# A change to a kernel

A Trainium2 kernel in raw Bass. Each change is traced through the code before it is run; then its result is given, and at the end why.

## The inputs

From the reference program:

~~~python
kernel_name = 'mk_adaln_d1_jaxref_r8_9a4510'
~~~

The reference program's inputs, by name, type and shape:

~~~text
L0_attn_x: float32 [8, 512, 128]
L0_attn_norm_w: float32 [128]
L0_attn_Wq: float32 [64, 128]
L0_attn_Wk: float32 [64, 128]
L0_attn_Wv: float32 [64, 128]
L0_attn_wi_w: float32 [1, 128]
L0_attn_wi_b: float32 [1]
L0_attn_wf_w: float32 [1, 128]
L0_attn_wf_b: float32 [1]
L0_attn_Wo: float32 [64, 128]
L0_attn_bo: float32 [64]
L0_attn_Wout: float32 [128, 64]
L0_ffn_Wr: float32 [128, 8]
L0_ffn_br: float32 [8]
L0_ffn_W1: float32 [8, 128, 256]
L0_ffn_b1: float32 [8, 256]
L0_ffn_W2: float32 [8, 256, 128]
L0_ffn_b2: float32 [8, 128]
L0_c: float32 [8, 128]
L0_wmod: float32 [128, 768]
~~~

## The kernel

This version passes the check below. Parts that the changes do not touch are left out, as marked.

~~~python
import concourse.bass as bass
from concourse import mybir
from contextlib import ExitStack
def adaln_mlstm_moe_kernel(
    nc: bass.Bass,
    x_in: bass.AP,
    norm_w: bass.AP,
    Wq: bass.AP,
    Wk: bass.AP,
    Wv: bass.AP,
    wi_w: bass.AP,
    wi_b: bass.AP,
    wf_w: bass.AP,
    wf_b: bass.AP,
    Wo: bass.AP,
    bo: bass.AP,
    Wout: bass.AP,
    Wr: bass.AP,
    br: bass.AP,
    W1: bass.AP,
    b1: bass.AP,
    W2: bass.AP,
# ... lines 23 to 26 left out
):
# ... lines 28 to 30 left out
    ALU = mybir.AluOpType
    ACT = mybir.ActivationFunctionType
    P = 128
    B, T, D = x_in.shape
    DH = Wq.shape[0]
    E = Wr.shape[1]
    FF = W1.shape[2]
    NT = T // P
    NU = FF // P
    N = E * NU
    LAG = 3
    NMOD = wmod.shape[1] // D
    LN_EPS, RMS_EPS = 1e-5, 1e-6
    SCALE = float(DH) ** -0.5
    FAR = 1e30
    NZ = DH + 2
    NS = DH + 1
    LO = 32
    GK = LO + E
    R_C, R_B1, R_WI, R_WF, R_NORM, R_END = 0, B, B + E * NU, B + E * NU + 1, B + E * NU + 2, B + E * NU + 3
    WIDTH = [T - P * j for j in range(NT)]
    START = [sum(WIDTH[:j]) for j in range(NT)]
    NW = sum(WIDTH)
    CONSTS = 8 + E
    POOL_STEPS = (1, 11, 12, 13, 14, 15)
    ctx = ExitStack()
    with ctx:
        def sb(name, shape, dt=fp32):
            return ctx.enter_context(nc.sbuf_tensor(name, shape, dt))
        def sem(name):
            return ctx.enter_context(nc.semaphore(name))
        ident = sb("ident", [P, P])
        ones = sb("ones", [P, P])
        tri = sb("tri", [P, P])
        far = sb("far", [P, P])
# ... lines 66 to 78 left out
        wr_sb = sb("wr_sb", [D, E])
# ... lines 80 to 103 left out
        gateT = sb("gateT", [GK, B * T], fp32r)
# ... lines 105 to 113 left out
        rms = sb("rms", [P, NT])
        rms2 = sb("rms2", [P, NT])
        rms_inv = sb("rms_inv", [P, NT])
        qT = sb("qT", [DH, T])
        kT = sb("kT", [DH, T])
        zg = sb("zg", [P, NT, 2])
        vs = sb("vs", [P, NT, NS])
        zo = sb("zo", [P, NT, DH])
        th = sb("th", [P, NT, DH])
        a_col = sb("a_col", [P, NT])
        m_row = sb("m_row", [1, T])
        mb = sb("mb", [P, NT, P])
        ew = sb("ew", [P, NW])
# ... lines 127 to 131 left out
        h2T = sb("h2T", [D, T])
        lg = sb("lg", [P, NT, E])
# ... lines 134 to 141 left out
        gates = sb("gates", [P, NT, E])
# ... lines 143 to 148 left out
        bank = [ctx.enter_context(nc.psum_tensor(f"bank{k}", [P, 512], fp32)) for k in range(8)]
        up_bank, gate_bank, y_bank = bank[0:2], bank[2:4], bank[4]
        bA, bB, bC = bank[5], bank[6], bank[7]
# ... lines 152 to 186 left out
        s_xn = [sem(f"s_xn{k}") for k in range(2)]
        s_xT = sem("s_xT")
# ... lines 189 to 193 left out
        s_mse = sem("s_mse")
        s_rms = sem("s_rms")
        s_rms2 = sem("s_rms2")
        s_ob = sem("s_ob")
        s_vz = sem("s_vz")
        s_z = sem("s_z")
        s_v = sem("s_v")
        s_zo = sem("s_zo")
        s_th = sem("s_th")
        s_F = sem("s_F")
        s_a = sem("s_a")
        s_aT = sem("s_aT")
        s_M = sem("s_M")
        s_Mb = sem("s_Mb")
        s_mask = sem("s_mask")
        s_E = sem("s_E")
        s_S = sem("s_S")
        s_P = sem("s_P")
# ... lines 212 to 220 left out
        s_h2 = sem("s_h2")
        s_h2hi = sem("s_h2hi")
        s_h2lo = sem("s_h2lo")
        s_lgp = sem("s_lgp")
        s_lg = sem("s_lg")
# ... lines 226 to 233 left out
        s_gates = sem("s_gates")
        s_gT = sem("s_gT")
        s_ghi = sem("s_ghi")
        s_glo = sem("s_glo")
# ... lines 238 to 240 left out
        s_hg = sem("s_hg")
# ... lines 242 to 251 left out
        out_v = out.rearrange("b (j p) d -> b p j d", p=P)
        def row(ap, b):
            return ap[:, bass.ds(b * T, T)]
        def bcast(ap, n):
            return ap.unsqueeze(2).to_broadcast([ap.shape[0], ap.shape[1], n])
        def wait_apart(eng, of, value):
            value = eng.to_reg(value)
            eng.wait_ge(s_const, CONSTS)
            eng.wait_ge(of, value)
        def los(n, by_pool):
            return sum(1 for m in range(n + 1) if (m % N in POOL_STEPS) == by_pool)
        def last_turns(body):
            body(B - 3, True, True, False, lambda n: True)
            body(B - 2, True, False, False, lambda n: True)
            body(B - 1, False, False, False, lambda n: n < N)
        @block.sync
        def _(sp):
            def load_x(b, n, of):
                sp.dma_start(x_all[:, b * T:(b + n) * T].rearrange("p (j d) -> p j d", j=n * NT),
                             x_v[b:b + n].rearrange("b p j d -> p b j d").rearrange("p b j d -> p (b j) d")).then_inc(of, 16)
# ... lines 272 to 276 left out
            load_x(1, 1, s_x_row1)
            sp.dma_start(wr_sb[:, :], Wr).then_inc(s_bc, 16)
            sp.dma_start(zb_bc[:, 0:1], wi_b.partition_broadcast(P)).then_inc(s_bc, 16)
            sp.dma_start(zb_bc[:, 1:2], wf_b.partition_broadcast(P)).then_inc(s_bc, 16)
# ... lines 281 to 285 left out
            sp.dma_start(b2_raw[0:E, :], b2).then_inc(s_b2, 16)
            sp.dma_start(b2_raw[LO:LO + E, :], b2).then_inc(s_b2, 16)
            load_x(2, B - 2, s_x_rest)
            with sp.Fori(0, B) as b:
                sp.wait_ge(s_o, b + 1)
                sp.dma_start(out_v[bass.ds(b, 1)].rearrange("b p j d -> p (b j) d"),
                             row(x_all, b).rearrange("p (j d) -> p j d", j=NT)).then_inc(s_out, 16)
            sp.wait_ge(s_out, 16 * B)
        @block.gpsimd
        def _(pool):
            g = nc.gpsimd
            g.memset(ident[:, :], 0.0).then_inc(s_pool, 1)
            g.memset(tri[:, :], 1.0).then_inc(s_pool, 1)
            g.memset(far[:, :], 0.0).then_inc(s_pool, 1)
            g.memset(sel, 0.0).then_inc(s_pool, 1)
            g.memset(minus_half[:, :], -0.5).then_inc(s_const, 1)
            pool.wait_ge(s_pool, 4)
            g.affine_select(out=ident[:, :], in_=ident[:, :], compare_op=ALU.not_equal, fill=1.0, base=0,
                            pattern=[[-1, P]], channel_multiplier=1).then_inc(s_const, 1)
            g.memset(ones[:, :], 1.0).then_inc(s_const, 1)
            g.memset(mean_col[:, :], 1.0 / D).then_inc(s_const, 1)
            g.memset(neg_row[:, :], -3e38).then_inc(s_const, 1)
# ... lines 308 to 313 left out
            g.affine_select(out=sel, in_=sel, compare_op=ALU.not_equal, fill=1.0, base=0,
                            pattern=[[-1, E], [0, P]], channel_multiplier=1).then_inc(s_pool, 1)
            pool.wait_ge(s_pool, 5)
            g.affine_select(out=sel, in_=sel, compare_op=ALU.not_equal, fill=1.0, base=-LO,
                            pattern=[[-1, E], [0, P]], channel_multiplier=1).then_inc(s_const, 1)
            pool.wait_ge(s_const, CONSTS)
            def norm(k, b):
                wait_apart(pool, s_mv[k], b + 1)
                g.tensor_scalar(var_eps[k][:, :], mv[k][:, :, 1], LN_EPS, None, ALU.add).then_inc(s_ve[k], 1)
                g.tensor_tensor(xc[k][:, :, :], row(x_all, b).rearrange("p (j d) -> p j d", j=NT),
                                bcast(mv[k][:, :, 0], D), ALU.subtract).then_inc(s_xc[k], 1)
                pool.wait_ge(s_ve[k], b + 1)
                g.tensor_tensor(rstd[k][:, :], var_eps[k][:, :], minus_half[:, :], ALU.pow).then_inc(s_rs[k], 1)
                pool.wait_ge(s_xc[k], b + 1)
                wait_apart(pool, s_rs[k], b + 1)
                g.tensor_tensor(xn[k][:, :, :], xc[k][:, :, :], bcast(rstd[k][:, :], D), ALU.mult).then_inc(s_xn[k], 1)
            def body(b, end, start, ahead, live):
                m1, m2 = b + 1, b + 2
                for t in range(LAG, N + LAG):
                    if t == 7 and end:
                        norm(1, m1)
                    if t == 8 and start:
                        pool.wait_ge(s_mse, m2 + 1)
                        g.tensor_tensor(rms[:, :], ms_eps[:, :], minus_half[:, :], ALU.pow).then_inc(s_rms, 1)
                    if t == 9 and ahead:
                        norm(0, b + 3)
                    if t == 10 and end:
                        pool.wait_ge(s_h2, m1 + 1)
                        pool.wait_ge(s_h2hi, m1 + 1)
                        g.tensor_tensor(row(h2_lo, m1), h2T[:, :], row(h2_hi, m1).bitcast(fp32), ALU.subtract).then_inc(s_h2lo, 1)
                    if live(t - 1) and (t - 1) % N in POOL_STEPS:
                        k = (t - 1) % 4
                        pool.wait_ge(s_hghi, b * N + t)
                        g.tensor_tensor(hg_lo[k][:, :], hg[k][:, :], hg_hi[k][:, :].bitcast(fp32), ALU.subtract).then_inc(s_lo_pool, 1)
            norm(0, 0)
            body(-2, False, True, True, lambda n: False)
            g.memset(gateT[:, :].bitcast(fp32), 0.0).then_inc(s_sel, 1)
            pool.wait_ge(s_whi, 1)
            g.tensor_tensor(w1_lo[:, :, :], w1_raw[:, :, :], w1_hi[:, :, :].bitcast(fp32), ALU.subtract).then_inc(s_wlo, 1)
            pool.wait_ge(s_whi, 2)
            g.tensor_tensor(w2_lo[:, :, :, :], w2_raw[:, :, :, :], w2_hi[:, :, :, :].bitcast(fp32), ALU.subtract).then_inc(s_wlo, 1)
            body(-1, True, True, True, lambda n: n >= N)
            with pool.Fori(0, B - 3) as b:
                body(b, True, True, True, lambda n: True)
            last_turns(body)
        @block.scalar
        def _(act):
            a = nc.scalar
            act.dma_start(small_rows[R_WF:R_NORM, :], wf_w).then_inc(s_small, 16)
            act.dma_start(small_rows[R_NORM:R_END, :], norm_w.rearrange("(a n) -> a n", a=1)).then_inc(s_small, 16)
            act.dma_start(qk_raw[0:DH, :], Wq).then_inc(s_wqkvo, 16)
            act.dma_start(qk_raw[DH:2 * DH, :], Wk).then_inc(s_wqkvo, 16)
            act.dma_start(vo_raw[0:DH, :], Wv).then_inc(s_wqkvo, 16)
            act.dma_start(vo_raw[DH:2 * DH, :], Wo).then_inc(s_wqkvo, 16)
            act.dma_start(wout_raw[:, :], Wout).then_inc(s_wqkvo, 16)
            act.wait_ge(s_cols, 1)
            a.activation(tanh_c[:, :], cols[:, R_C:R_C + B], ACT.Tanh, scale=0.5).then_inc(s_tanhc, 1)
            act.wait_ge(s_mods, 1)
            def weights(p, j):
                last = a.activation(ew[:, START[j]:START[j] + P], mb[:, j, :], ACT.Exp, bias=a_col[:, j:j + 1], scale=-1.0)
                if j < NT - 1:
                    last = a.activation(ew[:, START[j] + P:START[j] + WIDTH[j]], bB[:, P * (j + 1):T],
                                        ACT.Exp, bias=a_col[:, j:j + 1], scale=-1.0)
                last.then_inc(s_E, 1)
            def body(b, end, start, ahead, live, weights_hi=False):
                m1, m2 = b + 1, b + 2
                for t in range(LAG, N + LAG):
                    if t == N and end:
                        act.wait_ge(s_gT, m1 + 1)
                        a.activation(row(gateT, m1)[0:E, :], gate_bank[0][0:E, :], ACT.Copy).then_inc(s_ghi, 1)
                    if live(t):
                        n = t % N
                        act.wait_ge(s_up, b * N + (t + 1))
                        a.activation(hid[n % 4][:, :], up_bank[n % 2][:, :], ACT.Relu,
                                     bias=cols[:, R_B1 + n:R_B1 + n + 1]).then_inc(s_hid, 1)
                    if live(t - 1):
                        k = (t - 1) % 4
                        act.wait_ge(s_hg, b * N + t)
                        a.activation(hg_hi[k][:, :], hg[k][:, :], ACT.Copy).then_inc(s_hghi, 1)
                    if t == 4 and end:
                        act.wait_ge(s_hhT, m1 + 1)
                        a.activation(hhT[:, :], bB[0:DH, :], ACT.Copy).then_inc(s_hhc, 1)
                    if t == 5 and start:
                        act.wait_ge(s_xT, m2 + 1)
                        a.activation(hT[:, :], bA[:, :], ACT.Identity, bias=mods[:, 0, bass.ds(m2, 1)],
                                     scale=mods[:, 1, bass.ds(m2, 1)]).then_inc(s_hT, 1)
                    if t == 6 and start:
                        a.activation(sq[:, :], bA[:, :], ACT.Square, bias=mods[:, 0, bass.ds(m2, 1)],
                                     scale=mods[:, 1, bass.ds(m2, 1)]).then_inc(s_sq, 1)
                    if t == 7 and start:
                        act.wait_ge(s_qk, m2 + 1)
                        a.activation(qT[:, :], bB[0:DH, :], ACT.Copy)
                        a.activation(kT[:, :], bB[DH:2 * DH, :], ACT.Copy).then_inc(s_qkT, 1)
                        if weights_hi:
                            act.wait_ge(s_w1, 16)
                            a.activation(w1_hi[:, :, :], w1_raw[:, :, :], ACT.Copy).then_inc(s_whi, 1)
                            act.wait_ge(s_w2, 16)
                            a.activation(w2_hi[:, :, :, :], w2_raw[:, :, :, :], ACT.Copy).then_inc(s_whi, 1)
                    if t == 9 and end:
                        act.wait_ge(s_x2T, m1 + 1)
                        sh, sc = mods[:, 3, bass.ds(m1, 1)], mods[:, 4, bass.ds(m1, 1)]
                        a.activation(h2T[:, :], bC[:, :], ACT.Identity, bias=sh, scale=sc).then_inc(s_h2, 1)
                        a.activation(row(h2_hi, m1), bC[:, :], ACT.Identity, bias=sh, scale=sc).then_inc(s_h2hi, 1)
                    if t == 10 and start:
                        act.wait_ge(s_zo, m2 + 1)
                        a.activation(th[:, :, :], zo[:, :, :], ACT.Tanh, scale=0.5).then_inc(s_th, 1)
                    if t == 12 and end:
                        act.wait_ge(s_td, m1 + 1)
                        a.activation(top_e2[:, :], top_d[:, :], ACT.Exp).then_inc(s_te, 1)
                    if start and t in (14, 15, 16):
                        if t == 14:
                            act.wait_ge(s_mask, m2 + 1)
                        weights(m2, t - 14)
                        if t == 16:
                            weights(m2, 3)
                if live(N - 1):
                    act.wait_ge(s_dn, b * N + N)
                    a.activation(y_sb[:, :], y_bank[:, :], ACT.Copy, scale=mods[:, 5, bass.ds(b, 1)]).then_inc(s_ysb, 1)
            body(-2, False, True, True, lambda n: False, weights_hi=True)
            body(-1, True, True, True, lambda n: n >= N)
            with act.Fori(0, B - 3) as b:
                body(b, True, True, True, lambda n: True)
            last_turns(body)
        @block.vector
        def _(dve):
            v = nc.vector
            def norm_stats(k, b):
                for j in range(NT):
                    last = v.bn_stats(stats[k][:, j, :], x_all[:, bass.ds(b * T + j * P, P)])
                last.then_inc(s_st[k], 1)
            def norm_aggr(k, b):
                wait_apart(dve, s_st[k], b + 1)
                for j in range(NT):
                    last = v.bn_aggr(mv[k][:, j, :], stats[k][:, j, :])
                last.then_inc(s_mv[k], 1)
            dve.wait_ge(s_colsT, 1)
            v.tensor_copy(cols[:, :], bank[0][:, 0:R_END]).then_inc(s_cols, 1)
            dve.wait_ge(s_tanhc, 1)
            v.scalar_tensor_tensor(silu_c[:, :], tanh_c[:, :], 1.0, cols[:, R_C:R_C + B], ALU.add, ALU.mult).then_inc(s_silu, 1)
            dve.wait_ge(s_x0, 16)
            norm_stats(0, 0)
# ... lines 455 to 478 left out
            v.tensor_tensor(mods[:, 2, :], sign_g[:, 0, :], mag_g[:, 0, :], ALU.mult)
            v.tensor_tensor(mods[:, 5, :], sign_g[:, 1, :], mag_g[:, 1, :], ALU.mult).then_inc(s_dve0, 1)
            dve.wait_ge(s_const, CONSTS)
            v.tensor_copy(sel_r[:, :, :], sel).then_inc(s_sel, 1)
            def row_diag():
                dve.wait_ge(s_dve0, 3)
                v.tensor_tensor(diag_ga[:, :, :], ident[:, :].unsqueeze(1).to_broadcast([P, B, D]),
                                bcast(mods[:, 2, :], D), ALU.mult).then_inc(s_diag, 1)
            def row_weights():
                dve.wait_ge(s_gab, 1)
                for n in range(2):
                    v.scalar_tensor_tensor(wout_ga[:, 4 * n:4 * n + 4, :],
                                           bank[n][0:DH, :].rearrange("p (b d) -> p b d", b=4), 0.5,
                                           woutT[:, :].unsqueeze(1).to_broadcast([DH, 4, D]),
                                           ALU.mult, ALU.mult).then_inc(s_wga, 1)
            def b2_parts():
                v.memset(b2_hi[:, :].bitcast(fp32), 0.0)
                v.memset(b2_lo[:, :].bitcast(fp32), 0.0).then_inc(s_b2z, 1)
                dve.wait_ge(s_b2z, 1)
                dve.wait_ge(s_b2, 32)
                v.tensor_copy(b2_hi[0:E, :], b2_raw[0:E, :])
                v.tensor_copy(b2_hi[LO:LO + E, :], b2_raw[LO:LO + E, :]).then_inc(s_b2h, 1)
                dve.wait_ge(s_b2h, 1)
                v.tensor_tensor(b2_lo[0:E, :], b2_raw[0:E, :], b2_hi[0:E, :].bitcast(fp32), ALU.subtract).then_inc(s_b2l, 1)
            def scores_times_weights(m, j):
                src = (bC[:, 0:T], bA[:, 0:WIDTH[1]], bC[:, 0:WIDTH[2]], bA[:, WIDTH[1]:T])[j]
                dve.wait_ge(s_E, m * NT + (j + 1))
                dve.wait_ge(s_S, m * NT + (1, 3, 4, 3)[j])
                w = ew[:, START[j]:START[j] + WIDTH[j]]
                v.tensor_tensor(w, w, src, ALU.mult).then_inc(s_P, 1)
            def body(b, end, start, ahead, live, first=False):
                m1, m2 = b + 1, b + 2
                def middle(t):
                    if end:
                        if t == 3:
                            dve.wait_ge(s_den, m1 * 2 + 2)
                            v.reciprocal(rden[:, :], den[:, :]).then_inc(s_rd, 1)
                        if t == 6:
                            wait_apart(dve, s_x1, m1 + 1)
                            norm_stats(1, m1)
                        if t == 11:
                            dve.wait_ge(s_lgp, m1 + 1)
                            v.tensor_tensor(lg[:, :, :], bB[:, 0:NT * E].rearrange("p (j e) -> p j e", j=NT),
                                            br_bc[:, :].unsqueeze(1).to_broadcast([P, NT, E]), ALU.add).then_inc(s_lg, 1)
                        if t == 12:
                            dve.wait_ge(s_mx, m1 + 1)
                            v.tensor_tensor(top_d[:, :], mx[:, :, 1], mx[:, :, 0], ALU.subtract).then_inc(s_td, 1)
                            for j in range(NT):
                                last = v.max_index(ix[:, j, :], mx[:, j, :], lg[:, j, :])
                            last.then_inc(s_ix, 1)
                        if t == 13:
                            dve.wait_ge(s_te, m1 + 1)
                            v.tensor_scalar(top_s[:, :], top_e2[:, :], 1.0, None, ALU.add).then_inc(s_ts, 1)
                            dve.wait_ge(s_ix, m1 + 1)
                            v.tensor_tensor(gate_a[:, :, :], iota_b, ix[:, :, 0:1].to_broadcast([P, NT, E]), ALU.is_equal)
                            v.tensor_tensor(gate_b[:, :, :], iota_b, ix[:, :, 1:2].to_broadcast([P, NT, E]), ALU.is_equal)
                        if t == 14:
                            dve.wait_ge(s_g1, m1 + 1)
                            v.tensor_tensor(top_g[:, 1, :], top_g[:, 0, :], top_e2[:, :], ALU.mult).then_inc(s_g2, 1)
                            v.tensor_tensor(gate_a[:, :, :], gate_a[:, :, :], bcast(top_g[:, 0, :], E), ALU.mult)
                    if start:
                        if t == 9:
                            dve.wait_ge(s_rms, m2 + 1)
                            v.tensor_tensor(rms2[:, :], rms[:, :], rms[:, :], ALU.mult).then_inc(s_rms2, 1)
                            v.reciprocal(rms_inv[:, :], rms[:, :])
                            v.tensor_copy(vs[:, :, DH], rms[:, :])
                        if t == 10:
                            dve.wait_ge(s_vz, m2 + 1)
                            for j in range(NT):
                                last = v.scalar_tensor_tensor(zg[:, j, :], vz[:, j, DH:NZ], rms[:, j:j + 1],
                                                              zb_bc[:, :], ALU.mult, ALU.add)
                            last.then_inc(s_z, 1)
                        if t in (15, 16, 17):
                            scores_times_weights(m2, t - 15)
                    if ahead and t == 8:
                        norm_stats(0, b + 3)
                def after(t):
                    if end:
                        if t == 3:
                            dve.wait_ge(s_rd, m1 + 1)
                            v.tensor_tensor(hh[:, :, :], uh[:, :, :], bcast(rden[:, :], DH), ALU.mult).then_inc(s_hh, 1)
                        if t == 5:
                            dve.wait_ge(s_x1p, m1 + 1)
                            v.tensor_tensor(row(x_all, m1), row(x_all, m1), bC[:, :], ALU.add).then_inc(s_x1, 1)
                        if t == 6:
                            norm_aggr(1, m1)
                        if t == 11:
                            wait_apart(dve, s_lg, m1 + 1)
                            for j in range(NT):
                                last = v.max(mx[:, j, :], lg[:, j, :])
                            last.then_inc(s_mx, 1)
                        if t == 13:
                            dve.wait_ge(s_ts, m1 + 1)
                            v.reciprocal(top_g[:, 0, :], top_s[:, :]).then_inc(s_g1, 1)
                        if t == 14:
                            dve.wait_ge(s_g2, m1 + 1)
                            v.tensor_tensor(gate_b[:, :, :], gate_b[:, :, :], bcast(top_g[:, 1, :], E), ALU.mult).then_inc(s_gab2, 1)
                    if start:
                        if t == 7:
                            dve.wait_ge(s_ms, m2 + 1)
                            v.tensor_scalar(ms_eps[:, :], bA[:, 0:NT], RMS_EPS, None, ALU.add).then_inc(s_mse, 1)
                        if t == 9:
                            dve.wait_ge(s_ob, m2 + 1)
                            for j in range(NT):
                                last = v.scalar_tensor_tensor(zo[:, j, :], bB[:, j * DH:(j + 1) * DH], rms[:, j:j + 1],
                                                              bo_bc[:, :], ALU.mult, ALU.add)
                            last.then_inc(s_zo, 1)
                        if t == 10:
                            dve.wait_ge(s_rms2, m2 + 1)
                            v.tensor_tensor(vs[:, :, 0:DH], vz[:, :, 0:DH], bcast(rms2[:, :], DH), ALU.mult).then_inc(s_v, 1)
                        if t == 11:
                            dve.wait_ge(s_F, m2 + 1)
                            v.tensor_tensor(a_col[:, :], zg[:, :, 0], bA[:, F0:F0 + NT], ALU.subtract).then_inc(s_a, 1)
                        if t == 12:
                            dve.wait_ge(s_aT, m2 + 1)
                            v.tensor_tensor_scan(m_row[0:1, :], bA[0:1, :], neg_row[0:1, :], -3e38, ALU.max, ALU.max).then_inc(s_M, 1)
                        if t == 13:
                            dve.wait_ge(s_Mb, m2 + 1)
                            v.tensor_tensor(mb[:, :, :], bB[:, :].rearrange("p (j t) -> p j t", j=NT),
                                            far[:, :].unsqueeze(1).to_broadcast([P, NT, P]), ALU.add).then_inc(s_mask, 1)
                        if t == 17:
                            scores_times_weights(m2, 3)
                    if end and t == 14:
                        dve.wait_ge(s_gab2, m1 + 1)
                        v.tensor_tensor(gates[:, :, :], gate_a[:, :, :], gate_b[:, :, :], ALU.add).then_inc(s_gates, 1)
                    if ahead and t == 8:
                        norm_aggr(0, b + 3)
                for t in range(LAG, N + LAG):
                    if t == N and end:
                        dve.wait_ge(s_ghi, m1 + 1)
                        v.tensor_tensor(row(gateT, m1)[LO:LO + E, :], gate_bank[0][0:E, :],
                                        row(gateT, m1)[0:E, :].bitcast(fp32), ALU.subtract).then_inc(s_glo, 1)
                    if live(t):
                        n, k = t % N, t % 4
                        dve.wait_ge(s_gb, b * E + (t // NU + 1))
                        dve.wait_ge(s_hid, b * N + (t + 1))
                        v.tensor_tensor(hg[k][:, :], hid[k][:, :], gate_bank[n // NU % 2][:, :], ALU.mult).then_inc(s_hg, 1)
                    middle(t)
                    if live(t - 1) and (t - 1) % N not in POOL_STEPS:
                        k = (t - 1) % 4
                        dve.wait_ge(s_hghi, b * N + t)
                        v.tensor_tensor(hg_lo[k][:, :], hg[k][:, :], hg_hi[k][:, :].bitcast(fp32), ALU.subtract).then_inc(s_lo_dve, 1)
                    after(t)
                    if first and t == 6:
                        row_diag()
                    if first and t == 14:
                        row_weights()
                    if first and t == 10:
                        b2_parts()
                if start:
# ... lines 629 to 632 left out
                    dve.wait_ge(s_den, m2 * 2 + 1)
                    v.scalar_tensor_tensor(den[:, :], pv[:, :, DH], -1.0, den[:, :], ALU.mult, ALU.max).then_inc(s_den, 1)
                if live(N - 1):
                    dve.wait_ge(s_yT, b + 1)
                    v.tensor_tensor(row(x_all, b), row(x_all, b), bC[:, :], ALU.add).then_inc(s_o, 1)
            F0 = 8
            pv = bA[:, 0:NT * NS].rearrange("p (j n) -> p j n", j=NT)
# ... lines 640 to 650 left out
        def _(pe):
            t_ = nc.tensor
            pe.wait_ge(s_const, 2)
            pe.wait_ge(s_small, 80)
            t_.transpose(bank[0][:, 0:R_END], small_rows[:, :], ident[0:R_END, 0:R_END]).then_inc(s_colsT, 1)
            pe.wait_ge(s_wqkvo, 80)
            t_.transpose(bank[1][:, 0:2 * DH], qk_raw[:, :], ident[:, :])
            t_.transpose(bank[2][:, 0:2 * DH], vo_raw[:, :], ident[:, :])
            t_.transpose(bank[3][0:DH, 0:D], wout_raw[:, :], ident[:, :]).then_inc(s_wT, 1)
            pe.wait_ge(s_silu, 1)
            pe.wait_ge(s_wmod, 16)
# ... lines 662 to 666 left out
            def row_weights():
                pe.wait_ge(s_diag, 1)
                for n in range(2):
                    last = t_.matmul(bank[n][:, :], ones[:, :], diag_ga[:, 4 * n:4 * n + 4, :].rearrange("p b d -> p (b d)"),
                                     start=True, stop=True)
                last.then_inc(s_gab, 1)
            def scores(j, dst):
                t_.matmul(dst, kT[:, j * P:(j + 1) * P], qT[:, j * P:T], start=True, stop=True).then_inc(s_S, 1)
            def chain(b, end, start, t):
# ... lines 676 to 693 left out
                if start:
                    if t == 4:
                        pe.wait_ge(s_xn[0], m2 + 1)
                        if end:
                            pe.wait_ge(s_den, m1 * 2 + 2)
                        for j in range(NT):
                            last = t_.transpose(bA[:, j * P:(j + 1) * P], xn[0][:, j, :], ident[:, :])
                        last.then_inc(s_xT, 1)
                    if t == 6:
                        pe.wait_ge(s_hT, m2 + 1)
                        t_.matmul(bB[:, :], wqk[:, :], hT[:, :], start=True, stop=True).then_inc(s_qk, 1)
                    if t == 7:
                        pe.wait_ge(s_sq, m2 + 1)
# ... lines 707 to 718 left out
                if end:
                    if t == 9:
                        pe.wait_ge(s_xn[1], m1 + 1)
                        for j in range(NT):
                            last = t_.transpose(bC[:, j * P:(j + 1) * P], xn[1][:, j, :], ident[:, :])
                        last.then_inc(s_x2T, 1)
                    if t == 10:
                        pe.wait_ge(s_h2, m1 + 1)
                        if start:
                            pe.wait_ge(s_zo, m2 + 1)
                        for j in range(NT):
                            last = t_.matmul(bB[:, j * E:(j + 1) * E], h2T[:, j * P:(j + 1) * P], wr_sb[:, :], start=True, stop=True)
                        last.then_inc(s_lgp, 1)
                if start:
                    if t == 11:
                        pe.wait_ge(s_v, m2 + 1)
                        pe.wait_ge(s_z, m2 + 1)
                        F = bA[:, F0:F0 + NT]
                        t_.matmul(F, tri[:, :], zg[:, :, 1], start=True, stop=False, skip_group_check=True)
                        for k in range(1, NT):
                            last = t_.matmul(F[:, k:NT], ones[:, :], zg[:, 0:NT - k, 1], start=False, stop=k == NT - 1, skip_group_check=True)
                        last.then_inc(s_F, 1)
                    if t == 12:
                        pe.wait_ge(s_a, m2 + 1)
                        for j in range(NT):
                            last = t_.transpose(bA[0:1, j * P:(j + 1) * P], a_col[:, j:j + 1], ident[:, :])
                        last.then_inc(s_aT, 1)
                        if end:
                            pe.wait_ge(s_h2hi, m1 + 1)
                        scores(0, bC[:, 0:T])
                    if t == 13:
                        if end:
                            pe.wait_ge(s_lg, m1 + 1)
                        else:
                            pe.wait_ge(s_zo, m2 + 1)
                        pe.wait_ge(s_M, m2 + 1)
                        t_.matmul(bB[:, :], ones[0:1, :], m_row[0:1, :], start=True, stop=True).then_inc(s_Mb, 1)
                    if t == 14:
                        scores(1, bA[:, 0:WIDTH[1]])
                        scores(3, bA[:, WIDTH[1]:T])
                    if t == 16:
                        wait_apart(pe, s_P, m2 * NT + 1)
                        scores(2, bC[:, 0:WIDTH[2]])
                    if t == 18:
                        pe.wait_ge(s_P, m2 * NT + NT)
# ... lines 764 to 768 left out
            def body(b, end, start, ahead, live, first=False, opening=False):
                for t in range(LAG, N + LAG):
                    if live(t):
                        n = t % N
                        e, u = divmod(n, NU)
                        own = b if t < N else b + 1
                        if opening and t == N:
                            pe.wait_ge(s_wlo, 2)
                            pe.wait_ge(s_h2lo, 1)
                        if t == N and not opening:
                            wait_apart(pe, s_h2lo, own + 1)
                        if not (opening and t < N + 2):
                            pe.wait_ge(s_hid, b * N + (t - 1))
                        w_hi, w_lo = (w[:, e, u * P:(u + 1) * P] for w in (w1_hi, w1_lo))
                        hx, hl, dst = row(h2_hi, own), row(h2_lo, own), up_bank[n % 2][:, :]
                        t_.matmul(dst, w_hi, hx, start=True, stop=False)
                        t_.matmul(dst, w_lo, hx, start=False, stop=False)
                        t_.matmul(dst, w_hi, hl, start=False, stop=True).then_inc(s_up, 1)
                    if live(t - LAG):
                        n, k = (t - LAG) % N, (t - LAG) % 4
                        e, u = divmod(n, NU)
                        w_hi, w_lo = w2_hi[:, e, u, :], w2_lo[:, e, u, :]
                        pe.wait_ge(s_hghi, b * N + (n + 1))
                        t_.matmul(y_bank[:, :], w_hi, hg_hi[k][:, :], start=n == 0, stop=False)
                        t_.matmul(y_bank[:, :], w_lo, hg_hi[k][:, :], start=False, stop=False)
                        if n == 0:
                            t_.matmul(y_bank[:, :], b2_hi[:, :], row(gateT, b), start=False, stop=False)
                            t_.matmul(y_bank[:, :], b2_lo[:, :], row(gateT, b), start=False, stop=False)
                        if n in POOL_STEPS:
                            pe.wait_ge(s_lo_pool, b * los(N - 1, True) + los(n, True))
                        else:
                            pe.wait_ge(s_lo_dve, b * los(N - 1, False) + los(n, False))
                        t_.matmul(y_bank[:, :], w_hi, hg_lo[k][:, :], start=False, stop=n == N - 1).then_inc(s_dn, 1)
                    if live(t) and t % NU == 0:
                        own, e = (b, t // NU) if t < N else (b + 1, t // NU - E)
                        if t == N:
                            wait_apart(pe, s_glo, own + 1)
                        elif not (opening and t < N + 3):
                            wait_apart(pe, s_hg, b * N + (t - 2))
                        t_.matmul(gate_bank[e % 2][:, :], sel_r[:, e, :], row(gateT, own), start=True, stop=True).then_inc(s_gb, 1)
                    chain(b, end, start, t)
                    if t == N - 1 and end:
                        pe.wait_ge(s_gates, b + 2)
                        if live(N - 1):
                            wait_apart(pe, s_hg, b * N + (N - 2))
                        for k in range(NT):
                            last = t_.transpose(gate_bank[0][0:E, k * P:(k + 1) * P], gates[:, k, :], ident[:, :])
                        last.then_inc(s_gT, 1)
                    if first and t == 9:
                        row_weights()
                if live(N - 1):
                    pe.wait_ge(s_ysb, b + 1)
                    for k in range(NT):
                        last = t_.transpose(bC[:, k * P:(k + 1) * P], y_sb[:, k * P:(k + 1) * P], ident[:, :])
                    last.then_inc(s_yT, 1)
            F0 = 8
# ... lines 825 to 833 left out
_INS = ["L0_attn_x", "L0_attn_norm_w", "L0_attn_Wq", "L0_attn_Wk", "L0_attn_Wv", "L0_attn_wi_w", "L0_attn_wi_b",
        "L0_attn_wf_w", "L0_attn_wf_b", "L0_attn_Wo", "L0_attn_bo", "L0_attn_Wout", "L0_ffn_Wr", "L0_ffn_br",
        "L0_ffn_W1", "L0_ffn_b1", "L0_ffn_W2", "L0_ffn_b2", "L0_c", "L0_wmod"]
def kernel(**inputs):
# ... lines 838 to 843 left out
    for name in _INS:
        a = _np.ascontiguousarray(inputs[name])
        arrays[f"in_{name}_dram"] = a
        args.append(nc.dram_tensor(f"in_{name}_dram", a.shape, _mybir.dt.from_np(a.dtype), kind="ExternalInput").ap())
    shape = inputs["L0_attn_x"].shape
    args.append(nc.dram_tensor("out_0_dram", shape, _mybir.dt.float32, kind="ExternalOutput").ap())
# ... lines 850 to 853 left out
~~~

## The check

Each version is built for the chip and then run in the instruction-level simulator with its race detector on. The run must end, and the outputs must be finite and agree with the reference within bounds. A version can fail by a data race, a semaphore race, a deadlock, NaN or inf, wrong values, a read of memory that it has not written, or a refusal by the build. The simulator fills memory that was never written with NaN and refuses most reads of bytes that still belong to an earlier tile. The race detector takes semaphore waits and drains, with what follows from them, as order. Queue order serves between TensorE's matmuls and transposes, except in the row-tile case below; on another engine it does not order a compute instruction's write after an earlier compute instruction's read, whatever the distance. It also counts as data races, when nothing orders them, two engines on one PSUM bank and 32-partition quadrant, reads included; two matmuls from different row tiles of one tiling mode into one bank and quadrant; and two Pool instructions in which different Q7 cores both read or both write the same 16 partitions, the cores being counted from each operand's start partition. A wait on an engine's compute instruction covers its earlier compute instructions. Most reads of SBUF or PSUM bytes last written under another tensor's name are refused, padding included.

## Change 1, to the kernel above

~~~diff
--- before.py
+++ after.py
@@ -52,7 +52,7 @@
     START = [sum(WIDTH[:j]) for j in range(NT)]
     NW = sum(WIDTH)
     CONSTS = 8 + E
-    POOL_STEPS = (1, 11, 12, 13, 14, 15)
+    POOL_STEPS = (1, 8, 9, 10, 11, 12, 13, 14, 15)
     ctx = ExitStack()
     with ctx:
         def sb(name, shape, dt=fp32):
@@ -117,6 +117,7 @@
         qT = sb("qT", [DH, T])
         kT = sb("kT", [DH, T])
         zg = sb("zg", [P, NT, 2])
+        zp = sb("zp", [P, NT - 1])
         vs = sb("vs", [P, NT, NS])
         zo = sb("zo", [P, NT, DH])
         th = sb("th", [P, NT, DH])
@@ -197,6 +198,7 @@
         s_ob = sem("s_ob")
         s_vz = sem("s_vz")
         s_z = sem("s_z")
+        s_zp = sem("s_zp")
         s_v = sem("s_v")
         s_zo = sem("s_zo")
         s_th = sem("s_th")
@@ -317,7 +319,7 @@
             g.affine_select(out=sel, in_=sel, compare_op=ALU.not_equal, fill=1.0, base=-LO,
                             pattern=[[-1, E], [0, P]], channel_multiplier=1).then_inc(s_const, 1)
             pool.wait_ge(s_const, CONSTS)
-            def norm(k, b):
+            def norm(k, b, first=False):
                 wait_apart(pool, s_mv[k], b + 1)
                 g.tensor_scalar(var_eps[k][:, :], mv[k][:, :, 1], LN_EPS, None, ALU.add).then_inc(s_ve[k], 1)
                 g.tensor_tensor(xc[k][:, :, :], row(x_all, b).rearrange("p (j d) -> p j d", j=NT),
@@ -325,6 +327,8 @@
                 pool.wait_ge(s_ve[k], b + 1)
                 g.tensor_tensor(rstd[k][:, :], var_eps[k][:, :], minus_half[:, :], ALU.pow).then_inc(s_rs[k], 1)
                 pool.wait_ge(s_xc[k], b + 1)
+                if k == 0 and not first:
+                    wait_apart(pool, s_xT, b)
                 wait_apart(pool, s_rs[k], b + 1)
                 g.tensor_tensor(xn[k][:, :, :], xc[k][:, :, :], bcast(rstd[k][:, :], D), ALU.mult).then_inc(s_xn[k], 1)
             def body(b, end, start, ahead, live):
@@ -335,7 +339,7 @@
                     if t == 8 and start:
                         pool.wait_ge(s_mse, m2 + 1)
                         g.tensor_tensor(rms[:, :], ms_eps[:, :], minus_half[:, :], ALU.pow).then_inc(s_rms, 1)
-                    if t == 9 and ahead:
+                    if t == 5 and ahead:
                         norm(0, b + 3)
                     if t == 10 and end:
                         pool.wait_ge(s_h2, m1 + 1)
@@ -345,7 +349,7 @@
                         k = (t - 1) % 4
                         pool.wait_ge(s_hghi, b * N + t)
                         g.tensor_tensor(hg_lo[k][:, :], hg[k][:, :], hg_hi[k][:, :].bitcast(fp32), ALU.subtract).then_inc(s_lo_pool, 1)
-            norm(0, 0)
+            norm(0, 0, first=True)
             body(-2, False, True, True, lambda n: False)
             g.memset(gateT[:, :].bitcast(fp32), 0.0).then_inc(s_sel, 1)
             pool.wait_ge(s_whi, 1)
@@ -378,14 +382,14 @@
             def body(b, end, start, ahead, live, weights_hi=False):
                 m1, m2 = b + 1, b + 2
                 for t in range(LAG, N + LAG):
-                    if t == N and end:
-                        act.wait_ge(s_gT, m1 + 1)
-                        a.activation(row(gateT, m1)[0:E, :], gate_bank[0][0:E, :], ACT.Copy).then_inc(s_ghi, 1)
                     if live(t):
                         n = t % N
                         act.wait_ge(s_up, b * N + (t + 1))
                         a.activation(hid[n % 4][:, :], up_bank[n % 2][:, :], ACT.Relu,
                                      bias=cols[:, R_B1 + n:R_B1 + n + 1]).then_inc(s_hid, 1)
+                    if t == N - 1 and end:
+                        act.wait_ge(s_gT, m1 + 1)
+                        a.activation(row(gateT, m1)[0:E, :], gate_bank[0][0:E, :], ACT.Copy).then_inc(s_ghi, 1)
                     if live(t - 1):
                         k = (t - 1) % 4
                         act.wait_ge(s_hg, b * N + t)
@@ -423,9 +427,9 @@
                     if start and t in (14, 15, 16):
                         if t == 14:
                             act.wait_ge(s_mask, m2 + 1)
-                        weights(m2, t - 14)
                         if t == 16:
                             weights(m2, 3)
+                        weights(m2, t - 14)
                 if live(N - 1):
                     act.wait_ge(s_dn, b * N + N)
                     a.activation(y_sb[:, :], y_bank[:, :], ACT.Copy, scale=mods[:, 5, bass.ds(b, 1)]).then_inc(s_ysb, 1)
@@ -502,7 +506,7 @@
                 v.tensor_tensor(b2_lo[0:E, :], b2_raw[0:E, :], b2_hi[0:E, :].bitcast(fp32), ALU.subtract).then_inc(s_b2l, 1)
             def scores_times_weights(m, j):
                 src = (bC[:, 0:T], bA[:, 0:WIDTH[1]], bC[:, 0:WIDTH[2]], bA[:, WIDTH[1]:T])[j]
-                dve.wait_ge(s_E, m * NT + (j + 1))
+                dve.wait_ge(s_E, m * NT + (1, 2, 4, 3)[j])
                 dve.wait_ge(s_S, m * NT + (1, 3, 4, 3)[j])
                 w = ew[:, START[j]:START[j] + WIDTH[j]]
                 v.tensor_tensor(w, w, src, ALU.mult).then_inc(s_P, 1)
@@ -518,7 +522,7 @@
                             norm_stats(1, m1)
                         if t == 11:
                             dve.wait_ge(s_lgp, m1 + 1)
-                            v.tensor_tensor(lg[:, :, :], bB[:, 0:NT * E].rearrange("p (j e) -> p j e", j=NT),
+                            v.tensor_tensor(lg[:, :, :], bC[:, 0:NT * E].rearrange("p (j e) -> p j e", j=NT),
                                             br_bc[:, :].unsqueeze(1).to_broadcast([P, NT, E]), ALU.add).then_inc(s_lg, 1)
                         if t == 12:
                             dve.wait_ge(s_mx, m1 + 1)
@@ -548,9 +552,11 @@
                                 last = v.scalar_tensor_tensor(zg[:, j, :], vz[:, j, DH:NZ], rms[:, j:j + 1],
                                                               zb_bc[:, :], ALU.mult, ALU.add)
                             last.then_inc(s_z, 1)
-                        if t in (15, 16, 17):
+                            wait_apart(dve, s_z, m2 + 1)
+                            v.tensor_tensor_scan(zp[:, :], ones[:, 0:NT - 1], zg[:, 0:NT - 1, 1], 0.0, ALU.mult, ALU.add).then_inc(s_zp, 1)
+                        if t in (15, 17):
                             scores_times_weights(m2, t - 15)
-                    if ahead and t == 8:
+                    if ahead and t == 4:
                         norm_stats(0, b + 3)
                 def after(t):
                     if end:
@@ -596,23 +602,25 @@
                             dve.wait_ge(s_Mb, m2 + 1)
                             v.tensor_tensor(mb[:, :, :], bB[:, :].rearrange("p (j t) -> p j t", j=NT),
                                             far[:, :].unsqueeze(1).to_broadcast([P, NT, P]), ALU.add).then_inc(s_mask, 1)
-                        if t == 17:
+                        if t == 15:
+                            scores_times_weights(m2, 1)
+                        if t == 16:
                             scores_times_weights(m2, 3)
                     if end and t == 14:
                         dve.wait_ge(s_gab2, m1 + 1)
                         v.tensor_tensor(gates[:, :, :], gate_a[:, :, :], gate_b[:, :, :], ALU.add).then_inc(s_gates, 1)
-                    if ahead and t == 8:
+                    if ahead and t == 4:
                         norm_aggr(0, b + 3)
                 for t in range(LAG, N + LAG):
-                    if t == N and end:
-                        dve.wait_ge(s_ghi, m1 + 1)
-                        v.tensor_tensor(row(gateT, m1)[LO:LO + E, :], gate_bank[0][0:E, :],
-                                        row(gateT, m1)[0:E, :].bitcast(fp32), ALU.subtract).then_inc(s_glo, 1)
                     if live(t):
                         n, k = t % N, t % 4
                         dve.wait_ge(s_gb, b * E + (t // NU + 1))
                         dve.wait_ge(s_hid, b * N + (t + 1))
                         v.tensor_tensor(hg[k][:, :], hid[k][:, :], gate_bank[n // NU % 2][:, :], ALU.mult).then_inc(s_hg, 1)
+                    if t == N - 1 and end:
+                        dve.wait_ge(s_ghi, m1 + 1)
+                        v.tensor_tensor(row(gateT, m1)[LO:LO + E, :], gate_bank[0][0:E, :],
+                                        row(gateT, m1)[0:E, :].bitcast(fp32), ALU.subtract).then_inc(s_glo, 1)
                     middle(t)
                     if live(t - 1) and (t - 1) % N not in POOL_STEPS:
                         k = (t - 1) % 4
@@ -723,11 +731,9 @@
                             last = t_.transpose(bC[:, j * P:(j + 1) * P], xn[1][:, j, :], ident[:, :])
                         last.then_inc(s_x2T, 1)
                     if t == 10:
-                        pe.wait_ge(s_h2, m1 + 1)
-                        if start:
-                            pe.wait_ge(s_zo, m2 + 1)
-                        for j in range(NT):
-                            last = t_.matmul(bB[:, j * E:(j + 1) * E], h2T[:, j * P:(j + 1) * P], wr_sb[:, :], start=True, stop=True)
+                        pe.wait_ge(s_h2hi, m1 + 1)
+                        for j in range(NT):
+                            last = t_.matmul(bC[:, j * E:(j + 1) * E], h2T[:, j * P:(j + 1) * P], wr_sb[:, :], start=True, stop=True)
                         last.then_inc(s_lgp, 1)
                 if start:
                     if t == 11:
@@ -735,22 +741,18 @@
                         pe.wait_ge(s_z, m2 + 1)
                         F = bA[:, F0:F0 + NT]
                         t_.matmul(F, tri[:, :], zg[:, :, 1], start=True, stop=False, skip_group_check=True)
-                        for k in range(1, NT):
-                            last = t_.matmul(F[:, k:NT], ones[:, :], zg[:, 0:NT - k, 1], start=False, stop=k == NT - 1, skip_group_check=True)
-                        last.then_inc(s_F, 1)
+                        pe.wait_ge(s_zp, m2 + 1)
+                        t_.matmul(F[:, 1:NT], ones[:, :], zp[:, :], start=False, stop=True, skip_group_check=True).then_inc(s_F, 1)
                     if t == 12:
                         pe.wait_ge(s_a, m2 + 1)
                         for j in range(NT):
                             last = t_.transpose(bA[0:1, j * P:(j + 1) * P], a_col[:, j:j + 1], ident[:, :])
                         last.then_inc(s_aT, 1)
                         if end:
-                            pe.wait_ge(s_h2hi, m1 + 1)
+                            pe.wait_ge(s_lg, m1 + 1)
                         scores(0, bC[:, 0:T])
                     if t == 13:
-                        if end:
-                            pe.wait_ge(s_lg, m1 + 1)
-                        else:
-                            pe.wait_ge(s_zo, m2 + 1)
+                        pe.wait_ge(s_zo, m2 + 1)
                         pe.wait_ge(s_M, m2 + 1)
                         t_.matmul(bB[:, :], ones[0:1, :], m_row[0:1, :], start=True, stop=True).then_inc(s_Mb, 1)
                     if t == 14:
@@ -784,6 +786,13 @@
                         t_.matmul(dst, w_hi, hx, start=True, stop=False)
                         t_.matmul(dst, w_lo, hx, start=False, stop=False)
                         t_.matmul(dst, w_hi, hl, start=False, stop=True).then_inc(s_up, 1)
+                    if t == N - 1 and end:
+                        pe.wait_ge(s_gates, b + 2)
+                        if live(N - 1):
+                            wait_apart(pe, s_hg, b * N + (N - 2))
+                        for k in range(NT):
+                            last = t_.transpose(gate_bank[0][0:E, k * P:(k + 1) * P], gates[:, k, :], ident[:, :])
+                        last.then_inc(s_gT, 1)
                     if live(t - LAG):
                         n, k = (t - LAG) % N, (t - LAG) % 4
                         e, u = divmod(n, NU)
@@ -807,13 +816,6 @@
                             wait_apart(pe, s_hg, b * N + (t - 2))
                         t_.matmul(gate_bank[e % 2][:, :], sel_r[:, e, :], row(gateT, own), start=True, stop=True).then_inc(s_gb, 1)
                     chain(b, end, start, t)
-                    if t == N - 1 and end:
-                        pe.wait_ge(s_gates, b + 2)
-                        if live(N - 1):
-                            wait_apart(pe, s_hg, b * N + (N - 2))
-                        for k in range(NT):
-                            last = t_.transpose(gate_bank[0][0:E, k * P:(k + 1) * P], gates[:, k, :], ident[:, :])
-                        last.then_inc(s_gT, 1)
                     if first and t == 9:
                         row_weights()
                 if live(N - 1):
~~~

### Trace

1. The hunks, in order.
 - `POOL_STEPS` gains 8, 9, 10: who writes `hg_lo[k]`, and the counts of `s_lo_pool`, `s_lo_dve`.
 - New SBUF `zp` [128, NT-1] and semaphore `s_zp`.
 - Pool `norm` gains `first` and, for k=0, `wait_apart(pool, s_xT, b)` before the `xn` multiply. `norm(0, b+3)` moves from t=9 to t=5.
 - ACT: the `gateT` copy moves from t=N to t=N-1, after `hid`. `weights(m2, 3)` precedes weights 2 at t=16.
 - DVE: `s_E` thresholds become (1,2,4,3). Logits are read from `bC`. A scan writes `zp`. Score products are re-timed. `norm_stats`/`norm_aggr(0, b+3)` move from t=8 to t=4. The `s_glo` subtract moves to t=N-1.
 - PE: router logits go to `bC` after `s_h2hi`. F takes one matmul from `zp`. Waits at t=12 and t=13 change. The gate transposes move earlier within t=N-1.

2. Steps and sizes: t reaches 18 in `chain` and `POOL_STEPS` reaches 15, so N=16, LAG=3; B=8 and NT=4 fit `4 * n:4 * n + 4` and T=512. `zp` adds 12 bytes per partition, too little for a space sum.

3. `POOL_STEPS`. Can the new writer of `hg_lo[k]` overtake the PE read four steps back? Pool at step n waits `s_hghi` for n, which follows `s_hg`, `s_hid` and `s_up` for n. PE's up matmul of trip n is issued after the y matmuls of step n-4 (trip n-1), and those waited for the older writer. So both the old read and the old write are covered, whichever engine wrote. `los` counts from the same tuple: in one body Pool does 9 steps and DVE 7, and PE waits `b * los(N-1, …) + los(n, …)`. Body -1 supplies steps 0 (DVE) and 1 (Pool). The counts agree.

4. `zp`. DVE waits `wait_apart(dve, s_z, m2 + 1)`, then scans with state = 1·state + zg, giving prefix sums 0..2. The removed loop added to `F[k]` the sum of zg[0..k-1], and `F[:, 1:NT]` plus `zp` adds the same. `ones` was covered by `s_const`. PE waits `s_zp`. The next write of `zp` comes after DVE waited `s_F` at t=11, so the PE read is over. Both matmuls have the full 128-row contraction, and the second, without start, accumulates over bits that the first set. This closes.

5. Logits in `bC`. Its previous contents are the x2T transposes, read by ACT for `h2T` and then `h2_hi`; `pe.wait_ge(s_h2hi, m1 + 1)` covers both reads. DVE reads `bC` at t=11 and increments `s_lg`; PE waits `s_lg` before `scores(0, bC…)`. In body B-2 there are no scores, but PE waits `s_gates`, a later DVE instruction, before the y transposes into `bC`. `bB` at t=13 needs only the `zo` read done, and `s_zo` is now always waited. This holds.

6. Score products. ACT order is 0, 1, 3, 2, so (1,2,4,3) matches by j. DVE runs 0 and 1 at t=15, 3 at t=16 and 2 at t=17. `s_S` order is 0, 1, 3, 2, and j=2 waits 4. PE overwrites `bC` after `s_P` of 1, the product of j=0. At t=18 it waits all four. No cycle appears: ACT weights 1 at t=15 need `s_gT`, which needs `s_gates` from DVE's t=14.

7. Gate move. PE at t=15 waits `s_gates`, then `s_hg` >= b·16+14; `gate_bank[0]` holds an even expert, finished by step 13 when NU=2, or by step 11 when NU=4. ACT copies, DVE subtracts after `s_ghi`, and PE's gate matmul at t=16 waits `s_glo`. DVE's hg at step 15 reads bank 1 and precedes its wait on `s_ghi`. ACT does `hid` 15 before waiting on `s_gT`, and PE's up matmul 15 precedes the transposes. No cycle.

8. `norm(0, ·)` in the steady state, body b. Pool's write of `xn[0]` waits `s_xT` >= b+3, which PE gives at t=4 of body b, so PE has read the old `xn[0]`. `mv[0]`: DVE's `norm_aggr(0, b+3)` at t=4 rewrites what Pool read in `norm(0, b+2)` at t=5 of body b-1; DVE waited `s_rms` at t=9 of that body, a Pool instruction issued later, so those reads are covered. `xc[0]`: `norm(1, m1)` at t=7 waits `s_xc[1]`, an increment on a later Pool instruction, covering the old `xn[0]` multiply. Closed for these trips.

9. The first trip has fewer waits. Pool runs `norm(0, 0, first=True)`, whose last instruction reads `xc[0]` and `rstd[0]`. Then comes `body(-2, False, True, True, …)`: at t=3 and t=4 nothing, at t=5 `norm(0, 1)`. Its waits are `wait_apart(pool, s_mv[0], 2)`; then `var_eps`, then the write of `xc[0]`. `pool.wait_ge(s_ve[0], 2)` and `wait_apart(pool, s_xT, 1)` stand only after that write. Is the old read of `xc[0]` by the multiply covered by then? `s_xc[0]` >= 1 and `s_rs[0]` >= 1 cover only instructions before the multiply. What remains is `s_mv[0]` >= 2, from DVE.

10. DVE on that trip. With end and live both false, t=3 does nothing; at t=4 come `norm_stats(0, 1)`, `wait_apart(dve, s_st[0], 2)` and `norm_aggr(0, 1)`. None of these waits on Pool's norm. `s_const` covers only Pool's constants, which precede `norm(0, 0)`. Before the change, `ahead` stood at t=8, behind `dve.wait_ge(s_ms, m2 + 1)` at t=7, which came through PE from `s_xn[0]` >= 1; Pool itself stood behind `s_mse` at t=8. The move takes the work out from under both waits.

11. Consequences in body -2: DVE's `bn_aggr` into `mv[0]` is not ordered after Pool's reads of `mv[0][:, :, 1]` and `mv[0][:, :, 0]` in `norm(0, 0)`. Pool's write of `xc[0]` is not ordered after its own earlier multiply. On Pool queue order does not serve for a write after a read, and the Trainium skill's GPSIMD page says consecutive Pool instructions do not synchronise the cores. `rstd[0]` is safe, because `s_ve[0]` >= 2 is on a Pool instruction after the multiply.

12. Left-out lines of the DVE prologue and the lines around the body calls could hold a wait on Pool; the printed prologue (cols, silu, mods) needs only PE, ACT and DMAs, and the old placement needed no such wait. `norm_stats(0, 1)` also needs row 1 of x, whose wait is among the left-out lines.

13. Weighing: arithmetic, counts and progress close. The open places are `mv[0]` (DVE write against Pool reads) and `xc[0]` (Pool write against Pool read), both in body -2, and both independent of schedule for a detector that goes by waits. A data race is the forecast, with the left-out prologue the only thing that could close it.

Verdict before the run: it fails with a data race (chance of passing: 17 in 100).

### Result

The version failed with a data race.

~~~text
RaceCondition: Single-core race (core 0)
WRITE(mv0) without proper synchronization with prior op READ(mv0) which is Pool instruction #27, but this WRITE is only synchronized with Pool instructions through #26.
Prior Instruction I-128 :  PL TensorScalarPtr wait:S[s_mv0]>=R[Pool_val_1_124] out=[dt.float32@var_eps0_set:[[4, 128], [1, 4]]] in=[dt.float32@mv0_set+1:[[8, 128], [2, 4]], 0.00001] op0=AluOpType.add reverse0=False op1=AluOpType.bypass reverse1=False apply_transpose=False is_tensor_scalar_addr=False is_scalar_tensor_tensor=False is_tensor_tensor_scan=False negate_second_output=False  update:S[s_ve0]++1
Current Instruction I-906 : DVE BNStatsAggregate wait:S[s_st0]>=R[DVE_val_2_902] out=[dt.float32@mv0_set:[[8, 128], [1, 2]]] in=[dt.float32@stats0_set:[[24, 128], [1, 6]]] 
~~~

## Trying a fix

Steps 9 to 11 found this fault: I-906 is the `bn_aggr` of body -2 into `mv0`, I-128 (Pool #27) the `var_eps` read, and DVE covers Pool only through #26. A DVE wait on `s_xn[0]` before `norm_stats(0, b + 3)` supplies both `mv0` and `xc[0]`.

~~~diff
--- before.py
+++ after.py
@@ -558,4 +558,5 @@
                             scores_times_weights(m2, t - 15)
                     if ahead and t == 4:
+                        wait_apart(dve, s_xn[0], b + 3)
                         norm_stats(0, b + 3)
                 def after(t):
~~~

`norm(0, b + 2)` raises `s_xn[0]` to b + 3, so DVE writes `mv[0]` after Pool's reads. Pool's next `xc[0]` write waits for `s_mv[0]`, which now follows the old multiply. The next `s_xn[0]` increment follows this wait, and `norm(0, 0)` needs nothing from DVE's trip 4, so neither a semaphore race nor a cycle appears. The left-out lines and a second fault hidden behind the first remain the risk. Chance of passing: 86 in 100.

The patched version passed the check.

The pass confirms the cure: both reuses in body -2 now stand behind `norm(0, 0)`. The wait precedes `norm_stats(0, 1)`, which thus waits for `norm(0, 0)` as well; a wait directly before `norm_aggr(0, b + 3)` would do for `mv[0]` and `xc[0]`. Later trips already had this order through `s_rms`. The forecast's freedom from a cycle guessed at the left-out first increment of `s_mv[0]`. The patched version was not run on a chip.

## Why change 1 failed

The check supplies the rule: waits or drains, with what follows from them, must order a compute instruction's write after an earlier compute instruction's read, whether that read is on another engine or on the same queue, TensorE's queue aside. In the passing kernel the call stood at t == 8, behind `dve.wait_ge(s_ms, m2 + 1)` at t == 7, which likely reached `s_xn[0]` through PE.

By the Trainium skill's architecture page, engines run independently and unsynchronised access to one memory is a real hazard: a chip could compute from overwritten statistics.

The trace in hindsight. Steps 9 to 11 decided it and hold: on the first trip, with `end` and `live` false, no wait separated the old reads from the rewrite.

The doubt in step 12, that a left-out prologue line might wait on Pool's `norm(0, 0)`, is settled by the message. Step 12 is wrong that the printed prologue needs only PE, ACT and DMAs: it also waits on Pool, in `dve.wait_ge(s_const, CONSTS)`, but only for constants. The link through `s_ms` in step 10 rests partly on left-out lines.

The second place named, Pool's write of `xc[0]` after its own multiply, was never reported, since the run stopped at the first. The patched version orders it too, because `s_mv[0]` >= 2 follows `s_xn[0]` >= 1. The closures of steps 3 to 8 fit the pass.

To carry over. When work on a reused buffer moves earlier in a software-pipelined body, list the waits it moves past and replay the opening trip. That trip has no earlier trip's waits behind it, and flags may switch off some of its own, so check there that every earlier read, on another engine or the same one, is still covered.
